# A change to a kernel

A Trainium2 kernel in Tile for eight cores. Each change is traced through the code before it is run; then its result is given, and at the end why.

## The inputs

From the reference program:

~~~python
kernel_name = 'mk_adaln_d1_jaxref_r2_dcf314'
~~~

The reference program's inputs, by name, type and shape, before any split over the cores:

~~~text
L0_attn_x: bfloat16 [2, 4096, 512]
L0_attn_x_r: bfloat16 [1, 1, 512]
L0_attn_x_w: bfloat16 [1, 1, 512]
L0_attn_x_k: bfloat16 [1, 1, 512]
L0_attn_x_v: bfloat16 [1, 1, 512]
L0_attn_x_a: bfloat16 [1, 1, 512]
L0_attn_x_g: bfloat16 [1, 1, 512]
L0_attn_W_r: bfloat16 [512, 512]
L0_attn_W_w: bfloat16 [512, 512]
L0_attn_W_k: bfloat16 [512, 512]
L0_attn_W_v: bfloat16 [512, 512]
L0_attn_W_a: bfloat16 [512, 512]
L0_attn_W_g: bfloat16 [512, 512]
L0_attn_W_out: bfloat16 [512, 512]
L0_attn_b_out: bfloat16 [512]
L0_attn_gn_w: bfloat16 [512]
L0_attn_gn_b: bfloat16 [512]
L0_ffn_W1: bfloat16 [512, 2048]
L0_ffn_b1: bfloat16 [2048]
L0_ffn_W2: bfloat16 [2048, 512]
L0_ffn_b2: bfloat16 [512]
L0_c: bfloat16 [2, 512]
L0_wmod: bfloat16 [512, 3072]
~~~

## The kernel

This version passes the check below.

~~~python
import ml_dtypes
import numpy as np
import concourse.bass as bass
from concourse import mybir
from concourse.libnrt import ArmIdentity
from concourse.kernels.custom_comms.operand import get_peer_info
BF = mybir.dt.bfloat16
F32 = mybir.dt.float32
ALU = mybir.AluOpType
ACT = mybir.ActivationFunctionType
ENG = mybir.EngineType
GROUPS = [list(range(8))]
ALL = ("core_a", "core_b", "hbm")
LN_EPS = 1e-5
GN_EPS = 0.00064
ORDER = ["w", "k", "a", "v", "r", "g"]
def input_shard_spec():
    spec = {f"L0_attn_W_{j}": (("core_a", "core_b"), None) for j in ORDER}
    spec["L0_attn_W_out"] = (ALL, None)
    spec["L0_wmod"] = (None, ALL)
    return spec
def _tables():
    tbl = np.zeros((8, 128, 101), np.float32)
    for pid in range(8):
        tbl[pid, :, 0] = 0.0 if pid % 4 == 0 else 1.0
        tbl[pid, :, 97] = 1.0 if pid < 4 else 0.0
        tbl[pid, :, 98] = 0.0 if pid < 4 else 1.0
        tbl[pid, :, 99] = 1.0 if pid % 2 == 0 else 0.0
        tbl[pid, :, 100] = 0.0 if pid % 2 == 0 else 1.0
        for c in range(4):
            for j in range(8):
                m = 1.0 if (j // 4 == pid // 4 and j < pid) else 0.0
                tbl[pid, :, 1 + c * 8 + j] = m if j != 0 else 0.0
                tbl[pid, :, 33 + c * 8 + j] = (1.0 - m) if j != 0 else 0.0
                tbl[pid, :, 65 + c * 8 + j] = m
    blk = np.kron(np.eye(4), np.ones((32, 32))) / 32.0
    mats = np.concatenate([np.eye(128), np.eye(128) - blk, blk, np.ones((128, 128))], axis=1).astype(ml_dtypes.bfloat16)
    return tbl, mats
def kernel(tc, ins, outs):
    nc = tc.nc
    out = outs[0]
    tbl_np, mats_np = _tables()
    tbl = nc.inline_tensor(tbl_np)
    mats = nc.inline_tensor(mats_np)
    V, S, G, T, SP = nc.vector, nc.scalar, nc.gpsimd, nc.tensor, nc.sync
    x8 = ins["L0_attn_x"][:, :, :].rearrange("b n d -> (b n) d").rearrange("(r n) d -> r n d", r=8)
    outr = out[:, :, :].rearrange("b n d -> (b n) d").rearrange("(r t p) d -> t p r d", r=8, t=8, p=128)
    pid = SP.partition_id()
    arms = [ArmIdentity(i, n=128) for i in range(128)]
    place = {a.logical: a.pa for a in arms}
    with tc.sbuf_pool(name="per", bufs=1) as per, \
            tc.sbuf_pool(name="mid", bufs=1) as mid, \
            tc.sbuf_pool(name="gnp", bufs=2) as gnp, \
            tc.psum_pool(name="pmm", bufs=4) as pmm, \
            tc.psum_pool(name="ptp", bufs=2) as ptp, \
            tc.psum_pool(name="pgn", bufs=2) as pgn:
        xt = per.tile([128, 8, 512], BF, name="xt")
        WTo = per.tile([128, 8, 4, 64], BF, name="WTo")
        W1 = per.tile([128, 4, 2048], BF, name="W1")
        W2 = per.tile([128, 16, 512], BF, name="W2")
        cst = per.tile([128, 512], BF, name="cst")
        ident, Cm, Bm, ones = (cst[:, i * 128:(i + 1) * 128] for i in range(4))
        tb = per.tile([128, 101], F32, name="tb")
        vec = per.tile([128, 48], F32, name="vec")
        modc = per.tile([128, 24], F32, name="modc")
        rows = per.tile([128, 2, 512], BF, name="rows")
        epsl = per.tile([128, 3], F32, name="epsl")
        for i, e in enumerate((LN_EPS, GN_EPS, 512 * LN_EPS)):
            V.memset(epsl[:, i:i + 1], e)
        dec = mid.tile([128, 4, 1024], F32, name="dec")
        Pp = mid.tile([128, 4, 1024], BF, name="Pp")
        ak = mid.tile([128, 4, 1024], BF, name="ak")
        rT = mid.tile([128, 4, 1024], BF, name="rT")
        gT = mid.tile([128, 4, 1024], BF, name="gT")
        pay = mid.tile([128, 8], F32, name="pay")
        ev = mid.tile([128, 8, 8], F32, name="ev")
        carry = mid.tile([128, 32], F32, name="carry")
        zero1 = mid.tile([128, 1], F32, name="zero1")
        V.memset(zero1[:], 0.0)
        zeros = zero1[:, 0:1].to_broadcast([128, 512])
        Cc = mid.tile([128, 4, 128], BF, name="Cc")
        Dp = mid.tile([128, 4, 8], F32, name="Dp")
        Ep = mid.tile([128, 4, 8], F32, name="Ep")
        with tc.sbuf_pool(name="early", bufs=1) as early, \
                tc.sbuf_pool(name="rot", bufs=2) as rot:
            WT = [early.tile([128, 8, 4, 128], BF, name=f"WT{j}") for j in range(3)] + [WTo]
            hT = early.tile([128, 4, 1032], BF, name="hT")
            xxT = early.tile([128, 4, 1024], BF, name="xxT")
            c8 = early.tile([8, 128], BF, name="c8")
            vr = early.tile([48, 128], BF, name="vr")
            wm = early.tile([128, 4, 384], BF, name="wm")
            xh = early.tile([1, 512], BF, name="xh")
            wsl = [early.tile([128, 512], BF, name=f"wsl{i}") for i in range(7)]
            def vrow(q, lo, hi, name):
                t = ins[name]
                src = t[:].rearrange("(c p) -> c p", p=128) if len(t.shape) == 1 else \
                    t[:, :, :].rearrange("a b (c p) -> (a b c) p", p=128)
                q.dma_start(out=vr[lo:hi, :], in_=src)
            xv = x8[bass.ds(pid, 1)].rearrange("o (t p) d -> p (o t) d", p=128)
            wsrc = lambda i: ins[f"L0_attn_W_{(ORDER + ['out'])[i]}"][:, :]
            S.dma_start(out=cst[:, 0:128], in_=mats[:, 0:128])
            S.dma_start(out=c8[:], in_=ins["L0_c"][:, :].rearrange("a (c p) -> (a c) p", p=128))
            SP.dma_start(out=xt[:, 0:2, :], in_=xv[:, 0:2, :])
            SP.dma_start(out=tb[:], in_=tbl[bass.ds(pid, 1), :, :].rearrange("o p f -> (o p) f"))
            SP.dma_start(out=xh[:], in_=x8[bass.ds((pid + 7) % 8, 1), 1023, :])
            S.dma_start(out=wsl[0][:], in_=wsrc(0))
            SP.dma_start(out=xt[:, 2:4, :], in_=xv[:, 2:4, :])
            S.dma_start(out=wsl[1][:], in_=wsrc(1))
            S.dma_start(out=wm[:], in_=ins["L0_wmod"][:, :].rearrange("(ic p) n -> p ic n", p=128))
            for n, j in enumerate(ORDER):
                vrow(SP if n % 2 else G, 4 * n, 4 * n + 4, f"L0_attn_x_{j}")
            vrow(G, 24, 28, "L0_attn_gn_w")
            vrow(G, 28, 32, "L0_attn_gn_b")
            vrow(SP, 32, 48, "L0_ffn_b1")
            cc_f = early.tile([128, 8], F32, name="cc_f")
            sg = early.tile([128, 8], F32, name="sg")
            scb = early.tile([128, 2, 4], BF, name="scb")
            mpay = early.tile([128, 6], F32, name="mpay")
            mrec = early.tile([128, 8, 6], F32, name="mrec")
            wpay = [early.tile([128, 4, 128 if j < 3 else 64], BF, name=f"wpay{j}") for j in range(4)]
            idm = early.tile([128, 2, 128], BF, name="idm")
            st = early.tile([128, 9, 6], F32, name="st")
            mv = early.tile([128, 9, 2], F32, name="mv")
            rstd = early.tile([128, 9], F32, name="rstd")
            hh = early.tile([128, 4], F32, name="hh")
            sa, ca1, sb, cb1 = (modc[:, 4 * i:4 * i + 4] for i in (0, 1, 3, 4))
            mixc = lambda n, c: vec[:, 4 * n + c:4 * n + c + 1]
            def stats(t):
                V.bn_stats(st[:, t, :], xt[:, t, :])
            def aggr(ts):
                for t in ts:
                    V.bn_aggr(mv[:, t, :], st[:, t, :])
            def rstds(lo, hi):
                S.activation(rstd[:, lo:hi], mv[:, lo:hi, 1], ACT.Abs_reciprocal_sqrt, bias=epsl[:, 0:1])
            def normalized(t):
                xn = rot.tile([128, 512], BF, name="xn", bufs=4)
                V.tensor_scalar(out=xn[:], in0=xt[:, t, :], scalar1=mv[:, t, 0:1], scalar2=rstd[:, t:t + 1],
                                op0=ALU.subtract, op1=ALU.mult)
                return xn
            def straight(tps, t, xn):
                for c in range(4):
                    T.matmul(tps[c][:, t * 128:(t + 1) * 128], lhsT=xn[:, c * 128:(c + 1) * 128], rhs=ident,
                             start=True, stop=True)
            def warm(ps, n):
                for _ in range(n):
                    T.matmul(ps[:, 0:256], lhsT=ident, rhs=xt[:, 0, 0:256], start=True, stop=True)
            def turned(tps, t, xn):
                for c in range(4):
                    T.transpose(tps[c // 2][:, c % 2, t % 4 * 128:(t % 4 + 1) * 128], xn[:, c * 128:(c + 1) * 128], ident)
            def modulated(hf, srcs):
                for c in range(4):
                    S.activation(hT[:, c, 8 + hf * 512:520 + hf * 512], srcs[c], ACT.Identity,
                                 scale=ca1[:, c:c + 1], bias=sa[:, c:c + 1])
            def wblock(i):
                tp = pmm.tile([128, 4, 128], F32, name="mm")
                for ic in range(4):
                    for k in range(2):
                        T.matmul(tp[:, ic, :], lhsT=wsl[2 * i + k][:, ic * 128:(ic + 1) * 128], rhs=idm[:, k, :],
                                 start=(k == 0), stop=(k == 1))
                S.activation(wpay[i][:], tp[:], ACT.Copy)
            def lw(n, ic, oc):
                return WT[n // 2][:, 2 * oc + n % 2, ic, :]
            mixes = [rot.tile([128, 4, 512], BF, name=f"mix{i}", bufs=1) for i in range(6)]
            def scaled(n, hf, eng, slot):
                mix = mixes[slot]
                for c in range(4):
                    eng.tensor_scalar(out=mix[:, c, :], in0=xxT[:, c, half(hf)], scalar1=mixc(n, c), scalar2=0.0,
                                      op0=ALU.mult, op1=ALU.add)
                return mix
            def scaling(n, hf, slot):
                mix = mixes[slot]
                def piece(c):
                    S.activation(mix[:, c, :], xxT[:, c, half(hf)], ACT.Identity, scale=mixc(n, c))
                return mix, piece
            def summed(mix, hf, eng, cs=range(4)):
                hs = slice(8 + hf * 512, 520 + hf * 512)
                if eng is V:
                    V.tensor_tensor(out=mix[:], in0=mix[:], in1=hT[:, :, hs], op=ALU.add)
                else:
                    for c in cs:
                        eng.tensor_tensor(out=mix[:, c, :], in0=mix[:, c, :], in1=hT[:, c, hs], op=ALU.add)
            def mixed0(hf, slot):
                hs = slice(8 + hf * 512, 520 + hf * 512)
                mix = mixes[slot]
                def diff(c):
                    V.tensor_tensor(out=xxT[:, c, half(hf)], in0=hT[:, c, 7 + hf * 512:519 + hf * 512], in1=hT[:, c, hs],
                                    op=ALU.subtract)
                diff(0)
                for c in range(4):
                    if c == 0:
                        V.scalar_tensor_tensor(out=mix[:, c, :], in0=xxT[:, c, half(hf)], scalar=mixc(0, c), in1=hT[:, c, hs],
                                               op0=ALU.mult, op1=ALU.add)
                        diff(1)
                        continue
                    V.tensor_scalar(out=mix[:, c, :], in0=xxT[:, c, half(hf)], scalar1=mixc(0, c), scalar2=None, op0=ALU.mult)
                    if c < 3:
                        diff(c + 1)
                    V.tensor_tensor(out=mix[:, c, :], in0=mix[:, c, :], in1=hT[:, c, hs], op=ALU.add)
                return mix
            def bank(pool):
                return pool.tile([128, 512], F32, name="cen" if pool is pgn else "tp" if pool is ptp else "mm")
            def product(n, mix, oc, pool=pmm):
                ps = bank(pool)
                for ic in range(4):
                    T.matmul(ps[:], lhsT=lw(n, ic, oc), rhs=mix[:, ic, :], start=(ic == 0), stop=(ic == 3))
                return ps
            def products(n, mix, done, between=lambda oc: None):
                if n == 0:
                    pss = [pmm.tile([128, 512], F32, name="mm") for _ in range(4)]
                    for c in range(4):
                        for oc in range(4):
                            T.matmul(pss[oc][:], lhsT=lw(n, c, oc), rhs=mix[:, c, :], start=(c == 0), stop=(c == 3))
                    for oc in range(4):
                        done(oc, pss[oc])
                        between(oc)
                    return
                for oc in range(4):
                    done(oc, product(n, mix, oc))
                    between(oc)
            def half(hf):
                return slice(hf * 512, (hf + 1) * 512)
            def w_sig(hf):
                return lambda oc, ps: S.activation(dec[:, oc, half(hf)], ps[:], ACT.Sigmoid, scale=-1.0)
            def w_scan(hf, ocs=range(4)):
                for oc in ocs:
                    V.tensor_tensor_scan(out=Pp[:, oc, half(hf)], data0=dec[:, oc, half(hf)], data1=zeros,
                                         initial=1.0 if hf == 0 else Pp[:, oc, 511:512], op0=ALU.mult, op1=ALU.add)
            def k_tanh(hf):
                return lambda oc, ps: S.activation(ak[:, oc, half(hf)], ps[:], ACT.Tanh)
            al = [rT[:, :, half(hf)] for hf in range(2)]
            def a_sig(hf):
                return lambda oc, ps: S.activation(al[hf][:, oc, :], ps[:], ACT.Sigmoid)
            def a_mult(hf, q=slice(0, 4)):
                V.tensor_tensor(out=ak[:, q, half(hf)], in0=ak[:, q, half(hf)], in1=al[hf][:, q, :], op=ALU.mult)
            def v_copy(hf):
                return lambda oc, ps: S.activation(al[hf][:, oc, :], ps[:], ACT.Copy)
            def v_scan(hf):
                def product_of(oc):
                    V.tensor_tensor(out=al[hf][:, oc, :], in0=al[hf][:, oc, :], in1=ak[:, oc, half(hf)], op=ALU.mult)
                product_of(0)
                for oc in range(4):
                    if oc < 3:
                        product_of(oc + 1)
                    V.tensor_tensor_scan(out=ak[:, oc, half(hf)], data0=dec[:, oc, half(hf)], data1=al[hf][:, oc, :],
                                         initial=0.0 if hf == 0 else ak[:, oc, 511:512], op0=ALU.mult, op1=ALU.add)
            def g_sig(hf):
                return lambda oc, ps: S.activation(gT[:, oc, half(hf)], ps[:], ACT.Sigmoid)
            def r_sig(hf):
                return lambda oc, ps: S.activation(rT[:, oc, half(hf)], ps[:], ACT.Sigmoid)
            def carried(hf, ocs):
                for c in ocs:
                    V.scalar_tensor_tensor(out=ak[:, c, half(hf)], in0=Pp[:, c, half(hf)], scalar=carry[:, c * 8 + 7:c * 8 + 8],
                                           in1=ak[:, c, half(hf)], op0=ALU.mult, op1=ALU.add)
            def r_mult(hf, ocs):
                q = slice(ocs[0], ocs[-1] + 1)
                for w in (ak, Pp)[:2 - hf]:
                    V.tensor_tensor(out=w[:, q, half(hf)], in0=w[:, q, half(hf)], in1=rT[:, q, half(hf)], op=ALU.mult)
            sgn = early.tile([128, 2, 4], F32, name="sgn")
            mag = early.tile([128, 2, 4], F32, name="mag")
            dg = gT[:, 0, :].rearrange("p (q n) -> p q n", q=8)
            gab = early.tile([128, 512], BF, name="gab")
            bo = early.tile([128, 512], BF, name="bo")
            b2 = early.tile([128, 512], BF, name="b2")
            gbb2 = per.tile([128, 512], F32, name="gbb2")
            def gate_columns():
                for k, i in ((0, 2), (1, 5)):
                    V.tensor_scalar(out=sgn[:, k, :], in0=modc[:, 4 * i:4 * i + 4], scalar1=0.0, scalar2=2.0,
                                    op0=ALU.is_ge, op1=ALU.mult)
                    V.scalar_tensor_tensor(out=mag[:, k, :], in0=modc[:, 4 * i:4 * i + 4], scalar=-1.0,
                                           in1=modc[:, 4 * i:4 * i + 4], op0=ALU.mult, op1=ALU.max)
                V.tensor_scalar(out=modc[:, 16:20], in0=modc[:, 16:20], scalar1=512 ** 0.5, scalar2=None, op0=ALU.mult)
                V.tensor_scalar(out=mag[:], in0=mag[:], scalar1=0.25, scalar2=None, op0=ALU.max)
                V.scalar_tensor_tensor(out=mag[:].rearrange("p k c -> p (k c)"), in0=sgn[:].rearrange("p k c -> p (k c)"),
                                       scalar=-1.0, in1=mag[:].rearrange("p k c -> p (k c)"), op0=ALU.add, op1=ALU.mult)
            def gate_diagonals():
                for q in range(8):
                    G.tensor_scalar(out=dg[:, q, :], in0=ident, scalar1=mag[:, q // 4, q % 4:q % 4 + 1], scalar2=0.0,
                                    op0=ALU.mult, op1=ALU.add)
            def gate_rows():
                for k in range(2):
                    pr = pgn.tile([128, 512], F32, name="cen")
                    T.matmul(pr[:], lhsT=ones, rhs=dg[:, 4 * k:4 * k + 4, :].rearrange("p c n -> p (c n)"), start=True, stop=True)
                    S.activation(rows[:, k, :], pr[:], ACT.Copy)
            def gated_bias():
                G.tensor_tensor(out=gab[:], in0=rows[:, 0, :], in1=bo[:], op=ALU.mult)
            def gated_x(ts):
                for t in ts:
                    G.tensor_tensor(out=xt[:, t, :], in0=xt[:, t, :], in1=gab[:], op=ALU.add)
            def gn_square(f):
                S.activation(f[1][:], f[2][:], ACT.Square)
            def gn_front(hf, c, pool, square=True):
                sl = half(hf)
                cen = bank(pool)
                T.matmul(cen[:], lhsT=Cm, rhs=ak[:, c, sl], start=True, stop=(hf == 1))
                if hf == 0:
                    T.matmul(cen[:], lhsT=Cc[:, c, :], rhs=Pp[:, c, sl], start=False, stop=True)
                sq = gnp.tile([128, 512], BF, name="sq", bufs=4)
                if square:
                    S.activation(sq[:], cen[:], ACT.Square)
                wcen = gnp.tile([128, 512], BF, name="wcen", bufs=4)
                return wcen, sq, cen, c
            def gn_weigh(f):
                wcen, _, cen, c = f
                V.tensor_scalar(out=wcen[:], in0=cen[:], scalar1=vec[:, 24 + c:25 + c], scalar2=None, op0=ALU.mult)
            def gn_var(f, pool):
                var = bank(pool)
                T.matmul(var[:], lhsT=Bm, rhs=f[1][:], start=True, stop=True)
                return var
            def gn_rstd(var):
                rs = gnp.tile([128, 512], BF, name="rs", bufs=4)
                S.activation(rs[:], var[:], ACT.Abs_reciprocal_sqrt, bias=epsl[:, 1:2])
                return rs
            def gn_gate(hf, c, f, rs):
                wcen = f[0]
                V.tensor_tensor(out=wcen[:], in0=wcen[:], in1=rs[:], op=ALU.mult)
                V.scalar_tensor_tensor(out=gT[:, c, half(hf)], in0=wcen[:], scalar=vec[:, 28 + c:29 + c],
                                       in1=gT[:, c, half(hf)], op0=ALU.add, op1=ALU.mult)
            x1s = [dec[:, 2 * hf:2 * hf + 2, :].rearrange("p a (b f) -> p (a b) f", f=512) for hf in range(2)]
            h2s = [rT[:, :, half(hf)] for hf in range(2)]
            sms = [per.tile([128, 4], F32, name=f"sm{hf}") for hf in range(2)]
            vss = [per.tile([128, 4], F32, name=f"vs{hf}") for hf in range(2)]
            def out_mm(t, pool):
                ps = bank(pool)
                for ic in range(4):
                    T.matmul(ps[:], lhsT=gT[:, ic, t * 128:(t + 1) * 128], rhs=WTo[:, :, ic, :],
                             start=(ic == 0), stop=(ic == 3))
                return ps
            xns = {}
            def out_x1(t, ps):
                hf, tq = t // 4, t % 4
                x1, sm, vs = x1s[hf], sms[hf], vss[hf]
                V.scalar_tensor_tensor(out=x1[:, tq, :], in0=ps[:], scalar=1.0, in1=xt[:, t, :], op0=ALU.mult, op1=ALU.add,
                                       accum_out=sm[:, tq:tq + 1])
                V.tensor_scalar(out=sm[:, tq:tq + 1], in0=sm[:, tq:tq + 1], scalar1=-1.0 / 512, scalar2=None, op0=ALU.mult)
                xn = gnp.tile([128, 512], BF, name="tt", bufs=4)
                xns[t] = xn
                S.activation(xn[:], x1[:, tq, :], ACT.Square, bias=sm[:, tq:tq + 1], accum_out=vs[:, tq:tq + 1])
                S.activation(vs[:, tq:tq + 1], vs[:, tq:tq + 1], ACT.Abs_reciprocal_sqrt, bias=epsl[:, 2:3])
            def out_xn(t):
                hf, tq = t // 4, t % 4
                xn = xns.pop(t)
                V.tensor_scalar(out=xn[:], in0=x1s[hf][:, tq, :], scalar1=sms[hf][:, tq:tq + 1], scalar2=vss[hf][:, tq:tq + 1],
                                op0=ALU.add, op1=ALU.mult)
                return xn
            def out_turn(tps, t, xn):
                for c in range(4):
                    T.transpose(tps[c // 2][:, c % 2, (t % 4) * 128:(t % 4 + 1) * 128], xn[:, c * 128:(c + 1) * 128], ident)
            def out_h2(hf, tps, cols=slice(0, 512), on_act=(0, 1)):
                for c in (0, 2, 3, 1):
                    if c in on_act:
                        S.activation(h2s[hf][:, c, cols], tps[c // 2][:, c % 2, cols], ACT.Identity,
                                     scale=cb1[:, c:c + 1], bias=sb[:, c:c + 1])
                    else:
                        V.tensor_scalar(out=h2s[hf][:, c, cols], in0=tps[c // 2][:, c % 2, cols], scalar1=cb1[:, c:c + 1],
                                        scalar2=sb[:, c:c + 1], op0=ALU.mult, op1=ALU.add)
            with tc.collective(replica_groups=GROUPS, shared_outs=[mrec[:], ev[:]] + [w[:] for w in WT], sems=6) as cc:
                def send_w(j):
                    inc = cc.remote_dma_broadcast_einops(
                        WT[j][:].rearrange("p r i f -> p r (i f)"), wpay[j][:].rearrange("p i f -> p (i f)"),
                        remote_sem=cc.sems[1 + j], repeat="R p f -> S p R f")
                    cc.wait_inc(cc.sems[1 + j], inc, acquire=[WT[j][:]])
                with tc.manual_schedule(engines={ENG.PE, ENG.DVE, ENG.Activation, ENG.Pool}):
                    V.memset(mv[:], 1.0)
                    pc = pgn.tile([128, 8], BF, name="cen")
                    T.transpose(pc[:], c8[:], ident[0:8, 0:8])
                    V.tensor_copy(cc_f[:], pc[:])
                    S.activation(sg[:], cc_f[:], ACT.Sigmoid)
                    S.activation(rstd[:, 8:9], epsl[:, 0:1], ACT.Abs_reciprocal_sqrt)
                    stats(0)
                    V.tensor_tensor(out=scb[:].rearrange("p b c -> p (b c)"), in0=sg[:], in1=cc_f[:], op=ALU.mult)
                    for k in range(2):
                        V.tensor_scalar(out=idm[:, k, :], in0=ident, scalar1=tb[:, 99 + k:100 + k], scalar2=None, op0=ALU.mult)
                    stats(1)
                    aggr(range(0, 2))
                    rstds(0, 2)
                    wblock(0)
                    pm = pgn.tile([128, 6], F32, name="cen")
                    for j in range(3):
                        for ic in range(4):
                            T.matmul(pm[:, 2 * j:2 * j + 2], lhsT=wm[:, ic, j * 128:(j + 1) * 128], rhs=scb[:, :, ic],
                                     start=(ic == 0), stop=(ic == 3))
                    x0 = normalized(0)
                    V.tensor_copy(mpay[:], pm[:])
                    inc = cc.remote_dma_broadcast_einops(mrec[:], mpay[:], remote_sem=cc.sems[0], repeat="R p f -> S p R f")
                    cc.wait_inc(cc.sems[0], inc, acquire=[mrec[:]])
                    send_w(0)
                    for i in (2, 3):
                        SP.dma_start(out=wsl[i][:], in_=wsrc(i))
                    for w in [xt[0:1, 4, 0:1], xt[0:1, 6, 0:1], wsl[4][0:1, 0:1], wsl[5][0:1, 0:1], wsl[6][0:1, 0:1],
                              cst[0:1, 128:129], bo[0:1, 0:1], b2[0:1, 0:1]]:
                        G.tensor_copy(w, mpay[0:1, 0:1])
                    SP.dma_start(out=xt[:, 4:6, :], in_=xv[:, 4:6, :])
                    SP.dma_start(out=xt[:, 6:8, :], in_=xv[:, 6:8, :])
                    for i in range(4, 6):
                        SP.dma_start(out=wsl[i][:], in_=wsrc(i))
                    SP.dma_start(out=wsl[6][0:64, :], in_=wsrc(6))
                    SP.dma_start(out=cst[:, 128:512], in_=mats[:, 128:512])
                    SP.dma_start(out=bo[:], in_=ins["L0_attn_b_out"][:].partition_broadcast(128))
                    SP.dma_start(out=b2[:], in_=ins["L0_ffn_b2"][:].partition_broadcast(128))
                    x1 = normalized(1)
                    S.activation(gab[0:1, :], xh[:], ACT.Copy, scale=-1.0 / 512, accum_out=mv[0:1, 8, 0:1])
                    S.activation(gab[0:1, :], xh[:], ACT.Square, bias=mv[0:1, 8, 0:1], accum_out=mv[0:1, 8, 1:2])
                    S.activation(rstd[0:1, 8:9], mv[0:1, 8, 1:2], ACT.Abs_reciprocal_sqrt, scale=1.0 / 512, bias=epsl[0:1, 0:1])
                    stats(2)
                    stats(3)
                    aggr(range(2, 4))
                    rstds(2, 4)
                    pv = pmm.tile([128, 48], BF, name="mm")
                    T.transpose(pv[:], vr[:], ident[0:48, 0:48])
                    V.tensor_scalar(out=xh[:], in0=xh[:], scalar1=mv[0:1, 8, 0:1], scalar2=rstd[0:1, 8:9],
                                    op0=ALU.add, op1=ALU.mult)
                    x2 = normalized(2)
                    x3 = normalized(3)
                    mr = mrec[:].rearrange("p r (j b) -> p (r j) b", b=2)
                    V.tensor_scalar(out=modc[:], in0=mr[:, :, 0], scalar1=tb[:, 97:98], scalar2=None, op0=ALU.mult)
                    V.scalar_tensor_tensor(out=modc[:], in0=mr[:, :, 1], scalar=tb[:, 98:99], in1=modc[:],
                                           op0=ALU.mult, op1=ALU.add)
                    for i in (1, 4):
                        V.tensor_scalar(out=modc[:, 4 * i:4 * i + 4], in0=modc[:, 4 * i:4 * i + 4], scalar1=1.0,
                                        scalar2=None, op0=ALU.add)
                    V.tensor_copy(vec[:], pv[:])
                    ta = [bank(p) for p in (ptp, ptp, pgn, pgn)]
                    straight(ta, 0, x0)
                    straight(ta, 1, x1)
                    ph = pmm.tile([128, 4, 2], BF, name="mm")
                    idle = bank(pmm)
                    warm(idle, 4)
                    for c in range(4):
                        T.transpose(ph[:, c, 0:1], xh[:, c * 128:(c + 1) * 128], ident[0:1, 0:1])
                    warm(idle, 2)
                    straight(ta, 2, x2)
                    straight(ta, 3, x3)
                    modulated(0, [p[:] for p in ta])
                    V.tensor_tensor(out=hh[:], in0=ph[:, :, 0], in1=ca1, op=ALU.mult)
                    V.tensor_tensor(out=hh[:], in0=hh[:], in1=sa, op=ALU.add)
                    V.tensor_scalar(out=hT[:, :, 7], in0=hh[:], scalar1=tb[:, 0:1], scalar2=None, op0=ALU.mult)
                    wa = mixed0(0, 0)
                    ka = scaled(1, 0, G, 1)
                    wblock(1)
                    warm(idle, 4)
                    send_w(1)
                    a0 = scaled(2, 0, G, 2)
                    v0 = scaled(3, 0, G, 3)
                    r0 = scaled(4, 0, G, 4)
                    summed(ka, 0, V)
                    products(0, wa, w_sig(0))
                    for t in (4, 5, 6, 7):
                        stats(t)
                    aggr(range(4, 8))
                    rstds(4, 8)
                    S.activation(rstd[:, 8:9], epsl[:, 0:1], ACT.Sigmoid)
                    gate_columns()
                    gate_diagonals()
                    summed(v0, 0, G)
                    xb = [normalized(t) for t in range(4, 8)]
                    products(1, ka, k_tanh(0))
                    tb1 = [ptp.tile([128, 2, 512], BF, name="tp") for _ in range(2)]
                    for t in range(4, 8):
                        turned(tb1, t, xb[t - 4])
                    modulated(1, [tb1[c // 2][:, c % 2, :] for c in range(4)])
                    summed(a0, 0, V)
                    w_scan(0, range(0, 2))
                    products(2, a0, a_sig(0))
                    wblock(2)
                    send_w(2)
                    tp = pgn.tile([128, 4, 64], BF, name="cen")
                    for ic in range(4):
                        T.transpose(tp[:, ic, :], wsl[6][0:64, ic * 128:(ic + 1) * 128], ident[0:64, 0:64])
                    S.activation(wpay[3][:], tp[:], ACT.Copy)
                    wb = mixed0(1, 5)
                    products(0, wb, w_sig(1))
                    for Wf in (W1, W2):
                        V.tensor_copy(Wf[0:1, 0, 0:1], hT[0:1, 3, 1031:1032])
                    SP.dma_start(out=W1[:], in_=ins["L0_ffn_W1"][:, :].rearrange("(ic p) n -> p ic n", p=128))
                    SP.dma_start(out=W2[:], in_=ins["L0_ffn_W2"][:, :].rearrange("(kc p) n -> p kc n", p=128))
                    kb = scaled(1, 1, V, 0)
                    summed(kb, 1, V)
                    a1 = scaled(2, 1, G, 1)
                    send_w(3)
                    v1, piece = scaling(3, 1, 2)
                    products(1, kb, k_tanh(1), piece)
                    w_scan(0, range(2, 4))
                    summed(a1, 1, G)
                    gate_rows()
                    a_mult(0)
                    w_scan(1)
                    summed(v1, 1, G)
                    g0, piece = scaling(5, 0, 5)
                    products(3, v0, v_copy(0), piece)
                    summed(r0, 0, G)
                    v_scan(0)
                    products(2, a1, a_sig(1))
                    for c in range(4):
                        a_mult(1, slice(c, c + 1))
                    summed(g0, 0, G)
                    r1 = scaled(4, 1, G, 0)
                    products(3, v1, v_copy(1))
                    v_scan(1)
                    V.tensor_copy(pay[:, 0:4], ak[:, :, 1023])
                    V.tensor_copy(pay[:, 4:8], Pp[:, :, 1023])
                    def gated_w(ics):
                        for ic in ics:
                            G.tensor_tensor(out=WTo[:, :, ic, :], in0=WTo[:, :, ic, :],
                                            in1=rows[:, 0, :].rearrange("p (r f) -> p r f", r=8), op=ALU.mult)
                    summed(r1, 1, G, range(0, 1))
                    inc = cc.remote_dma_broadcast_einops(ev[:], pay[:], remote_sem=cc.sems[5], repeat="R p f -> S p R f")
                    cc.wait_inc(cc.sems[5], inc, acquire=[ev[:]])
                    summed(r1, 1, G, range(1, 4))
                    g1, piece = scaling(5, 1, 1)
                    products(4, r0, r_sig(0), piece)
                    summed(g1, 1, G)
                    gated_bias()
                    gated_w(range(4))
                    r_mult(0, range(0, 2))
                    r_mult(0, range(2, 4))
                    gated_x(range(8))
                    G.tensor_tensor(out=gbb2[:], in0=rows[:, 1, :], in1=b2[:], op=ALU.mult)
                    for kc in range(16):
                        G.tensor_tensor(out=W2[:, kc, :], in0=W2[:, kc, :], in1=rows[:, 1, :], op=ALU.mult)
                    evr = ev[:].rearrange("p r f -> p f r")
                    m3 = lambda o: tb[:, o:o + 32].rearrange("p (c r) -> p c r", c=4)
                    V.tensor_tensor(out=Dp[:], in0=evr[:, 4:8, :], in1=m3(1), op=ALU.mult)
                    V.tensor_tensor(out=Ep[:], in0=evr[:, 0:4, :], in1=m3(65), op=ALU.mult)
                    V.tensor_tensor(out=Dp[:], in0=Dp[:], in1=m3(33), op=ALU.add)
                    V.tensor_tensor_scan(out=carry[:], data0=Dp[:].rearrange("p c r -> p (c r)"),
                                         data1=Ep[:].rearrange("p c r -> p (c r)"), initial=0.0, op0=ALU.mult, op1=ALU.add)
                    for c in range(4):
                        V.tensor_scalar(out=Cc[:, c, :], in0=Cm, scalar1=carry[:, c * 8 + 7:c * 8 + 8], scalar2=None, op0=ALU.mult)
                    carried(1, range(0, 2))
                    products(5, g0, g_sig(0))
                    fa = [gn_front(0, c, pgn) for c in range(2)]
                    for f in fa:
                        gn_weigh(f)
                    pr = [product(4, r1, 0)]
                    r_sig(1)(0, pr[0])
                    fa += [gn_front(0, c, ptp) for c in range(2, 4)]
                    carried(1, range(2, 4))
                    for f in fa[2:]:
                        gn_weigh(f)
                    va = [gn_var(fa[c], pgn) for c in range(2)]
                    pr.append(product(4, r1, 1))
                    va += [gn_var(fa[c], ptp) for c in range(2, 4)]
                    ra = [gn_rstd(v) for v in va]
                    pr += [product(4, r1, oc) for oc in range(2, 4)]
                    for oc in range(1, 4):
                        r_sig(1)(oc, pr[oc])
                    for c in range(4):
                        gn_gate(0, c, fa[c], ra[c])
                    for oc in range(4):
                        g_sig(1)(oc, product(5, g1, oc, pgn if oc in (1, 2) else pmm))
                    S.activation(rstd[:, 8:9], epsl[:, 0:1], ACT.Abs_reciprocal_sqrt)
                    r_mult(1, range(0, 2))
                    r_mult(1, range(2, 4))
        with tc.sbuf_pool(name="late", bufs=1, reuse_waits="tile") as late:
            land = [late.tile([128, 7, 512 if t < 6 else 256], BF, name=f"land{t}") for t in range(10)]
            def neurons(hf, kc, ps, cols=slice(0, 512)):
                for ic in (0, 2, 3, 1):
                    T.matmul(ps[:, cols], lhsT=W1[:, ic, kc * 128:(kc + 1) * 128], rhs=h2s[hf][:, ic, cols],
                             start=(ic == 0), stop=(ic == 1))
            def rectified(kc, ps, on_act):
                h = late.tile([128, 512], BF, name="h1", bufs=18)
                if on_act:
                    S.activation(h[:], ps[:], ACT.Relu, bias=vec[:, 32 + kc:33 + kc])
                else:
                    V.tensor_scalar(out=h[:], in0=ps[:], scalar1=vec[:, 32 + kc:33 + kc], scalar2=0.0,
                                    op0=ALU.add, op1=ALU.max)
                return h
            def biased(hf):
                for tq in range(4):
                    G.tensor_tensor(out=x1s[hf][:, tq, :], in0=x1s[hf][:, tq, :], in1=gbb2[:], op=ALU.add)
            def hidden(hf):
                h1 = []
                for kc in range(16):
                    ps = bank(pmm)
                    neurons(hf, kc, ps)
                    h1.append(rectified(kc, ps, kc % 2 == 0))
                biased(hf)
                return h1
            def contract(hf, h1, cc):
                x1 = x1s[hf]
                for tq in range(4):
                    t = hf * 4 + tq
                    for n0, n1, sem in ((0, 512, t),) if t < 6 else ((0, 256, 2 * t - 6), (256, 512, 2 * t - 5)):
                        ps = pmm.tile([128, 512], F32, name="mm")
                        for kc in range(16):
                            T.matmul(ps[:, 0:n1 - n0], lhsT=h1[kc][:, tq * 128:(tq + 1) * 128], rhs=W2[:, kc, n0:n1],
                                     start=(kc == 0), stop=(kc == 15))
                        y = gnp.tile([128, n1 - n0], BF, name=f"y{n1 - n0}")
                        V.tensor_tensor(out=y[:], in0=ps[:, 0:n1 - n0], in1=x1[:, tq, n0:n1], op=ALU.add)
                        for arm in tc.SwitchCoreId([ENG.Pool, ENG.SP], n=128):
                            r = arm.logical % 8
                            if r == 0:
                                SP.dma_start(out=outr[t][:, 0, n0:n1], in_=y[:])
                                if t == 0:
                                    cc.wait_entry_barrier(synchronizes=[l[:] for l in land])
                                cc.wait_inc(cc.sems[sem], 80, acquire=[land[sem][:]])
                                SP.dma_start(out=outr[t][:, 1:8, n0:n1], in_=land[sem][:])
                            else:
                                peer = get_peer_info(arm.pa, place[arm.logical - r])
                                cc.remote_dma(land[sem][:, r - 1, :], y[:], remote_sem=cc.sems[sem], pid=peer.peer_pid,
                                              routing_id=peer.peer_routing_id, dma_engine_mask=peer.peer_dma_mask)
            with tc.manual_schedule(engines={ENG.PE, ENG.Activation, ENG.DVE}):
                lo, hi = slice(0, 256), slice(256, 512)
                o = [out_mm(t, pmm) for t in range(4)]
                out_x1(0, o[0])
                out_x1(1, o[1])
                xn0 = out_xn(0)
                out_x1(2, o[2])
                xn1 = out_xn(1)
                out_x1(3, o[3])
                fb = [gn_front(1, c, pgn, square=False) for c in range(2)]
                xn2 = out_xn(2)
                tps = [ptp.tile([128, 2, 512], BF, name="tp") for _ in range(2)]
                out_turn(tps, 0, xn0)
                out_turn(tps, 1, xn1)
                out_h2(0, tps, lo, (1,))
                xn3 = out_xn(3)
                fb += [gn_front(1, c, pmm) for c in range(2, 4)]
                pk = [bank(pmm) for _ in range(2)]
                for kc in range(2):
                    neurons(0, kc, pk[kc], lo)
                out_turn(tps, 2, xn2)
                out_turn(tps, 3, xn3)
                for f in fb[2:]:
                    gn_weigh(f)
                out_h2(0, tps, hi)
                for f in fb[:2]:
                    gn_square(f)
                    gn_weigh(f)
                pk += [bank(pmm) for _ in range(2)]
                for kc in range(2, 4):
                    neurons(0, kc, pk[kc], lo)
                ha = []
                for kc in range(4):
                    neurons(0, kc, pk[kc], hi)
                    ha.append(rectified(kc, pk[kc], True))
                ob, nb, rb = {}, [], []
                for kc in range(4, 16):
                    ps = bank(pmm)
                    neurons(0, kc, ps)
                    ha.append(rectified(kc, ps, kc < 10 or kc % 2 == 0))
                    if kc in (4, 6):
                        rb += [gn_rstd(v) for v in [gn_var(fb[c], pgn) for c in range(kc - 4, kc - 2)]]
                    if 5 <= kc < 9:
                        gn_gate(1, kc - 5, fb[kc - 5], rb[kc - 5])
                    if 10 <= kc < 14:
                        ob[kc - 6] = out_mm(kc - 6, pgn)
                    if 11 <= kc < 15:
                        out_x1(kc - 7, ob[kc - 7])
                    if kc >= 14:
                        nb.extend(out_xn(t) for t in range(2 * kc - 24, 2 * kc - 22))
                tps = [ptp.tile([128, 2, 512], BF, name="tp") for _ in range(2)]
                for t in range(4):
                    out_turn(tps, t, nb[t])
                out_h2(1, tps)
            biased(0)
            with tc.collective(replica_groups=GROUPS, shared_outs=[l[:] for l in land], sems=10) as cc:
                contract(0, ha, cc)
                hb = hidden(1)
                contract(1, hb, cc)
~~~

## The check

Each version is built for the chip and then run in the instruction-level simulator with its race detector on. The run must end, and the outputs must be finite and agree with the reference within bounds. A version can fail by a data race, a semaphore race, a deadlock, NaN or inf, wrong values, a read of memory that it has not written, or a refusal by the build. The simulator fills memory that was never written with NaN and refuses most reads of bytes that still belong to an earlier tile. Tile gives a tile its slot at its first write; tiles of one tag take their slots in the order in which the code first writes them, while other ready work may be reordered; a deadlock over slots is found when the kernel is built. The race detector takes semaphore waits and drains, with what follows from them, as order. Queue order serves between TensorE's matmuls and transposes, except in the row-tile case below; on another engine it does not order a compute instruction's write after an earlier compute instruction's read, whatever the distance. It also counts as data races, when nothing orders them, two engines on one PSUM bank and 32-partition quadrant, reads included; two matmuls from different row tiles of one tiling mode into one bank and quadrant; and two Pool instructions in which different Q7 cores both read or both write the same 16 partitions, the cores being counted from each operand's start partition. A wait on an engine's compute instruction covers its earlier compute instructions. Most reads of SBUF or PSUM bytes last written under another tensor's name are refused, padding included.

## Change 1, to the kernel above

~~~diff
--- before.py
+++ after.py
@@ -131,7 +131,8 @@
                 for t in ts:
                     V.bn_aggr(mv[:, t, :], st[:, t, :])
             def rstds(lo, hi):
-                S.activation(rstd[:, lo:hi], mv[:, lo:hi, 1], ACT.Abs_reciprocal_sqrt, bias=epsl[:, 0:1])
+                G.tensor_scalar(out=rstd[:, lo:hi], in0=mv[:, lo:hi, 1], scalar1=LN_EPS, scalar2=-0.5,
+                                op0=ALU.add, op1=ALU.pow)
             def normalized(t):
                 xn = rot.tile([128, 512], BF, name="xn", bufs=4)
                 V.tensor_scalar(out=xn[:], in0=xt[:, t, :], scalar1=mv[:, t, 0:1], scalar2=rstd[:, t:t + 1],
@@ -161,9 +162,10 @@
             def lw(n, ic, oc):
                 return WT[n // 2][:, 2 * oc + n % 2, ic, :]
             mixes = [rot.tile([128, 4, 512], BF, name=f"mix{i}", bufs=1) for i in range(6)]
-            def scaled(n, hf, eng, slot):
+            def scaled(n, hf, eng, slot, between=lambda c: None):
                 mix = mixes[slot]
                 for c in range(4):
+                    between(c)
                     eng.tensor_scalar(out=mix[:, c, :], in0=xxT[:, c, half(hf)], scalar1=mixc(n, c), scalar2=0.0,
                                       op0=ALU.mult, op1=ALU.add)
                 return mix
@@ -185,17 +187,26 @@
                 def diff(c):
                     V.tensor_tensor(out=xxT[:, c, half(hf)], in0=hT[:, c, 7 + hf * 512:519 + hf * 512], in1=hT[:, c, hs],
                                     op=ALU.subtract)
+                def shared(c):
+                    V.tensor_scalar(out=mix[:, c, :], in0=xxT[:, c, half(hf)], scalar1=mixc(0, c), scalar2=None, op0=ALU.mult)
+                def plus(c):
+                    V.tensor_tensor(out=mix[:, c, :], in0=mix[:, c, :], in1=hT[:, c, hs], op=ALU.add)
                 diff(0)
-                for c in range(4):
-                    if c == 0:
-                        V.scalar_tensor_tensor(out=mix[:, c, :], in0=xxT[:, c, half(hf)], scalar=mixc(0, c), in1=hT[:, c, hs],
-                                               op0=ALU.mult, op1=ALU.add)
-                        diff(1)
-                        continue
-                    V.tensor_scalar(out=mix[:, c, :], in0=xxT[:, c, half(hf)], scalar1=mixc(0, c), scalar2=None, op0=ALU.mult)
-                    if c < 3:
-                        diff(c + 1)
-                    V.tensor_tensor(out=mix[:, c, :], in0=mix[:, c, :], in1=hT[:, c, hs], op=ALU.add)
+                shared(0)
+                diff(1)
+                plus(0)
+                shared(1)
+                diff(2)
+                plus(1)
+                diff(3)
+                if hf == 0:
+                    for c in (2, 3):
+                        S.activation(mix[:, c, :], xxT[:, c, half(hf)], ACT.Identity, scale=mixc(0, c))
+                else:
+                    shared(2)
+                    shared(3)
+                plus(2)
+                plus(3)
                 return mix
             def bank(pool):
                 return pool.tile([128, 512], F32, name="cen" if pool is pgn else "tp" if pool is ptp else "mm")
@@ -204,9 +215,9 @@
                 for ic in range(4):
                     T.matmul(ps[:], lhsT=lw(n, ic, oc), rhs=mix[:, ic, :], start=(ic == 0), stop=(ic == 3))
                 return ps
-            def products(n, mix, done, between=lambda oc: None):
+            def products(n, mix, done, between=lambda oc: None, last=pmm):
                 if n == 0:
-                    pss = [pmm.tile([128, 512], F32, name="mm") for _ in range(4)]
+                    pss = [bank(pmm) for _ in range(3)] + [bank(last)]
                     for c in range(4):
                         for oc in range(4):
                             T.matmul(pss[oc][:], lhsT=lw(n, c, oc), rhs=mix[:, c, :], start=(c == 0), stop=(c == 3))
@@ -365,7 +376,6 @@
                     T.transpose(pc[:], c8[:], ident[0:8, 0:8])
                     V.tensor_copy(cc_f[:], pc[:])
                     S.activation(sg[:], cc_f[:], ACT.Sigmoid)
-                    S.activation(rstd[:, 8:9], epsl[:, 0:1], ACT.Abs_reciprocal_sqrt)
                     stats(0)
                     V.tensor_tensor(out=scb[:].rearrange("p b c -> p (b c)"), in0=sg[:], in1=cc_f[:], op=ALU.mult)
                     for k in range(2):
@@ -400,7 +410,9 @@
                     x1 = normalized(1)
                     S.activation(gab[0:1, :], xh[:], ACT.Copy, scale=-1.0 / 512, accum_out=mv[0:1, 8, 0:1])
                     S.activation(gab[0:1, :], xh[:], ACT.Square, bias=mv[0:1, 8, 0:1], accum_out=mv[0:1, 8, 1:2])
-                    S.activation(rstd[0:1, 8:9], mv[0:1, 8, 1:2], ACT.Abs_reciprocal_sqrt, scale=1.0 / 512, bias=epsl[0:1, 0:1])
+                    G.tensor_scalar(out=rstd[0:1, 8:9], in0=mv[0:1, 8, 1:2], scalar1=1.0 / 512, scalar2=LN_EPS,
+                                    op0=ALU.mult, op1=ALU.add)
+                    G.tensor_scalar(out=rstd[0:1, 8:9], in0=rstd[0:1, 8:9], scalar1=-0.5, scalar2=None, op0=ALU.pow)
                     stats(2)
                     stats(3)
                     aggr(range(2, 4))
@@ -439,16 +451,14 @@
                     wblock(1)
                     warm(idle, 4)
                     send_w(1)
-                    a0 = scaled(2, 0, G, 2)
-                    v0 = scaled(3, 0, G, 3)
-                    r0 = scaled(4, 0, G, 4)
                     summed(ka, 0, V)
-                    products(0, wa, w_sig(0))
                     for t in (4, 5, 6, 7):
                         stats(t)
                     aggr(range(4, 8))
-                    rstds(4, 8)
-                    S.activation(rstd[:, 8:9], epsl[:, 0:1], ACT.Sigmoid)
+                    a0 = scaled(2, 0, G, 2)
+                    v0 = scaled(3, 0, G, 3, lambda c: rstds(4, 8) if c == 0 else None)
+                    r0 = scaled(4, 0, G, 4)
+                    products(0, wa, w_sig(0), last=ptp)
                     gate_columns()
                     gate_diagonals()
                     summed(v0, 0, G)
~~~

### Trace

1. The hunks, in order.
- `rstds`: an ACT activation becomes a Pool `tensor_scalar` (add, pow) from `mv[:, lo:hi, 1]` to `rstd[:, lo:hi]`.
- `scaled`: gains a `between(c)` hook, called before each piece.
- `mixed0`: reordered. c=0 loses its fused op, and for hf=0 pieces 2 and 3 of the multiply move to ACT.
- `products`: gains `last`, so for n=0 the fourth bank may come from `ptp` (tag `tp`).
- The ACT write of `rstd[:, 8:9]` at the start is removed.
- The halo rstd: one ACT op becomes two Pool ops on `rstd[0:1, 8:9]`.
- The first half: `stats`/`aggr` of tiles 4 to 7 move ahead of `a0`. `rstds(4, 8)` runs inside `v0`, `products(0, wa, ...)` takes `last=ptp`, and the ACT Sigmoid write to `rstd[:, 8:9]` is removed.

2. Does the new `rstds` compute the same value? Formerly it was 1/sqrt(|var + 1e-5|), with `epsl[:, 0:1]` holding LN_EPS. Now it is `scalar1=LN_EPS, scalar2=-0.5`, `op0=ALU.add, op1=ALU.pow`, so (var + 1e-5)^-0.5. The variance from `bn_aggr` is never negative, so the base is at least about 1e-5 and no NaN arises. Shapes: `rstds(0, 2)` has [128, 2] in and out, and `rstds(4, 8)` has [128, 4]. The input steps two fp32 elements along the partition, and dim 0 steps one row.

3. Are the operands legal on Pool? `mv`, `rstd` and the immediates are SBUF fp32 or constants. The Trainium skill's PSUM page denies GpSimd any PSUM operand; none is present. The Trainium skill does not say which ALU operations Pool offers, so whether `pow` is accepted there remains a residual doubt. The same goes for `scalar2=None` on Pool, since earlier Pool calls always passed 0.0 with an add. VectorE calls use None freely through the same call form, and nothing printed forbids it on Pool.

4. Halo value. `mv[0:1, 8, 1:2]` receives the `accum_out` of Square, with `mv[0:1, 8, 0:1]` as the negative mean in its bias. The first Pool op gives sum * (1/512) + LN_EPS; the second raises that to -0.5. This equals the old `scale=1.0 / 512, bias=epsl[0:1, 0:1]`. The reader is `V.tensor_scalar(out=xh[:], ... scalar2=rstd[0:1, 8:9]`.

5. Is the Pool pair ordered? The second op reads and overwrites what the first wrote. The Trainium skill's GPSIMD page warns that consecutive Pool instructions are no barrier between cores; here both touch partition 0 only, from start partition 0, so one Q7 core serves both. Tile also tracks the read-after-write through the `rstd` tile and supplies its wait. The read by V is a cross-engine dependency tracked in the same way.

6. Do the removed ACT writes leave bytes unwritten? The remaining uses of `rstd` column 8 are partition 0 by Pool, its read by V, and the late `S.activation(rstd[:, 8:9], epsl[:, 0:1], ACT.Abs_reciprocal_sqrt)`, which only writes. Partitions 1 to 127 of column 8 are read nowhere. Columns 0 to 7 are written by `rstds(0, 2)`, `rstds(2, 4)` and `rstds(4, 8)` before `normalized(t)` for those t. The removed lines therefore only touched table state. The Trainium skill's ScalarE page says the back end puts a load before each activation that needs one, so Sigmoid stays correct without its warmer.

7. `mixed0(0, 0)` by hand. V issues diff0, shared0, diff1, plus0, shared1, diff2, plus1, diff3. ACT then computes mix[2] and mix[3] from `xxT[:, 2]` and `xxT[:, 3]`, both already written by diff2 and diff3. Then V does plus2 and plus3. Each piece ends as xx * m + h, so all four are covered exactly once. Does rounding move? Piece 0 now rounds its product to bf16 before the add, as pieces 1 to 3 did before. That is the same class of error and stays small.

8. Can the ACT detour race or stall? ACT writes `mix[:, c, :]` after V's diff, and V's plus reads it afterwards; Tile tracks both edges. In ACT order these two follow `modulated(0, ...)` and precede `wblock(1)`'s copy. They depend only on earlier V work and on `vec`, written by `V.tensor_copy(vec[:], pv[:])`. No earlier V instruction waits on a later ACT one, so no cycle closes.

9. `mixed0(1, 5)`: diff0, shared0, diff1, plus0, shared1, diff2, plus1, diff3, shared2, shared3, plus2, plus3. All are on V, and every read has an earlier writer. At the left edge, `hT[:, c, 7 + 512]` is column 519, the last column of the first half.

10. The `tp` tag. First writes in order: `ta[0]`, `ta[1]` (straight), `pss[3]` of `products(0, wa)`, then the two `tb1` tiles. With two slots, `pss[3]` needs a `ta` tile released, whose last reader is `modulated(0, ...)`, earlier on ACT. The `tb1` tiles need the other `ta` and `pss[3]`. The latter's last reader is `w_sig` at oc=3, issued inside `products(0, ...)` before any `turned`. Sizes: 512 fp32 and 2 x 512 bf16 are both 2 KiB, one bank.

11. The `mm` tag before that: `wblock(0)`, `pv`, `ph`, `idle`, `wblock(1)`, then three `pss`. `idle` is last written by `warm(idle, 4)`, which precedes `products(0, ...)`. With one fewer `mm` claim, later claims only come earlier. In the second `products(0, wb, w_sig(1))`, `last` defaults to `pmm`, making four as before. Different tiles that are live at the same time hold different banks, so ACT's read of one does not meet PE's write of another such tile.

12. The moved statistics. `stats(4..7)` read `xt[:, 4:8, :]`, filled by SP DMAs traced well above; V waits on them. `aggr(range(4, 8))` follows, then Pool does the four `a0` pieces, `between(0)` runs `rstds(4, 8)`, and Pool continues with `v0`. Could Pool wait on V while V waits on Pool? V's work up to `aggr` needs from Pool only `ka`, through `summed(ka, 0, V)`, and `ka` is issued earlier. `gate_columns` comes later on V and is independent. `send_w(1)` stays ahead of the new Pool wait, so no peer is held by it in a circle.

13. Aliases: `a0`, `v0`, `r0` still use slots 2, 3 and 4 on their first writes, and `xb` is normalized after `rstds(4, 8)`. No tile grows, so no space sum is needed.

14. Weighing. No ordering, slot or value fault was found. The riskiest new access is the `ptp` bank for `pss[3]`, closed by `w_sig(0)` reading it before `tb1` is first written. The residual doubt is a refusal of the Pool `pow` form. The forecast is a pass.

Verdict before the run: it passes the check (chance of passing: 84 in 100).

### Result

The version was refused by the build.

~~~text
AssertionError: tensor_scalar on nc.gpsimd: op0=add and op1=pow must each be one of bypass, add, subtract, mult, max, min, is_equal, is_gt, is_ge, is_le, is_lt, the Pool engine's TENSOR_SCALAR op set (neuron-cc: NCC_IXCG966 "Instruction engine check failed (Pool)"; a bit-vector op pair is a Vector-engine-only form there, NCC_IBIR766). not_equal and the bit-vector ops run on nc.vector.tensor_scalar; divide, pow, mod and abs_max on neither engine's tensor_scalar
~~~

## Trying a fix

The build refuses a Pool `tensor_scalar` with `op0=add` and `op1=pow`: the message leaves `pow` out of Pool's set and says that neither engine's `tensor_scalar` has it. The pair stands in the new `rstds`, first reached by `rstds(0, 2)`. Step 3 left this form open as a doubt. The same slip stands in the halo code, whose second Pool op has `op0=ALU.pow` on `rstd[0:1, 8:9]`; it would be refused next. A repair has to supply 1/sqrt(var + 1e-5) from an operation that exists. Moving the lines to V would not help. The passing kernel already computes both values with ACT's `Abs_reciprocal_sqrt`, so those two places return to it, while the new banks, split multiply, hook and earlier statistics stay.

~~~diff
--- before.py
+++ after.py
@@ -132,6 +132,5 @@
                     V.bn_aggr(mv[:, t, :], st[:, t, :])
             def rstds(lo, hi):
-                G.tensor_scalar(out=rstd[:, lo:hi], in0=mv[:, lo:hi, 1], scalar1=LN_EPS, scalar2=-0.5,
-                                op0=ALU.add, op1=ALU.pow)
+                S.activation(rstd[:, lo:hi], mv[:, lo:hi, 1], ACT.Abs_reciprocal_sqrt, bias=epsl[:, 0:1])
             def normalized(t):
                 xn = rot.tile([128, 512], BF, name="xn", bufs=4)
@@ -411,7 +410,5 @@
                     S.activation(gab[0:1, :], xh[:], ACT.Copy, scale=-1.0 / 512, accum_out=mv[0:1, 8, 0:1])
                     S.activation(gab[0:1, :], xh[:], ACT.Square, bias=mv[0:1, 8, 0:1], accum_out=mv[0:1, 8, 1:2])
-                    G.tensor_scalar(out=rstd[0:1, 8:9], in0=mv[0:1, 8, 1:2], scalar1=1.0 / 512, scalar2=LN_EPS,
-                                    op0=ALU.mult, op1=ALU.add)
-                    G.tensor_scalar(out=rstd[0:1, 8:9], in0=rstd[0:1, 8:9], scalar1=-0.5, scalar2=None, op0=ALU.pow)
+                    S.activation(rstd[0:1, 8:9], mv[0:1, 8, 1:2], ACT.Abs_reciprocal_sqrt, scale=1.0 / 512, bias=epsl[0:1, 0:1])
                     stats(2)
                     stats(3)
~~~

No `pow` remains, and both ACT forms stood in the passing kernel. The new placement is `rstds(4, 8)` on ACT, after `wblock(1)` and before `w_sig(0)`. It waits for `aggr(range(4, 8))` on V, which needs from Pool only `ka`, issued earlier, so no circle closes. The refusal hid the rest of the change, `pss[3]` as the third `tp` tile and the ACT pieces of `mixed0` among it. Both count out cleanly, so a pass is likely. Chance of passing: 88 in 100.

The patched version passed the check.

The pass confirms that the `pow` forms were the fault and that the new `tp` claim and the ACT pieces of `mixed0` hold together; no hunk was tested alone, and the patched version was not run on a chip. The patch cures the fault. It gives up the part of the change that moved the reciprocal square roots to Pool, yet leaves ACT's two removed writes of `rstd[:, 8:9]` out. No other `ALU.pow` is printed. One sentence above is too narrow: `aggr(range(4, 8))` needs more from Pool than `ka`, since `stats(4)` to `stats(7)` read loads of `xt` that wait for Pool's `G.tensor_copy` into `xt[0:1, 4, 0:1]` and `xt[0:1, 6, 0:1]`. Those copies are issued earlier too, so still no circle closes.

## Why change 1 failed

An operation has to be in the set that the issuing engine's instruction takes, whatever its operands and value; the build's message gives that set. Before the change the same values came from ACT's `Abs_reciprocal_sqrt`, and each Pool `tensor_scalar` used `op0=ALU.mult, op1=ALU.add`, both allowed, so the passing kernel kept the rule.

On a chip. The build refuses this version, so no program exists and nothing reaches a chip.

The trace in hindsight. Step 3 went wrong. It asked the right question, left `pow` as "a residual doubt", and step 14 let the forecast outweigh it. Its "nothing printed forbids it" speaks of `scalar2=None`, and nothing printed permitted `pow` either. The printed code gave a warning: `pow` stood nowhere in the passing kernel on any engine, so the change brought in a new operation on a new engine. Step 4 checked the halo's value and passed over the legality of its `op0=ALU.pow`.

Step 3's other doubt was `scalar2=None` on Pool; the patched version has no such Pool call.

Step 12 is also false for the failing version where it says that V "needs from Pool only `ka`": V's `normalized` calls and the `xh` scaling wait for Pool's `rstd` as well. Those Pool instructions are issued earlier, so no cycle follows. In the patched version ACT writes `rstd`, but the statement still leaves out the Pool copies into `xt` that the loads read by `stats(4)` to `stats(7)` wait for; its conclusion stands.

Step 11 lists `ph` before `idle`, which is the order of their `tile()` calls; slots go by first write, and the first `warm(idle, 4)` writes `idle` before the transposes write `ph`. Its conclusion does not depend on that order. The trace named no second fault, and the patched version's pass showed none.

To carry over. When a change gives an instruction a new operation or moves it to another engine, check each of its operations, here `op0` and `op1`, against the set that this engine's instruction takes; an operation that the passing code uses nowhere is a warning. `pow` is refused on Pool's `tensor_scalar` and on VectorE's too.
